# A change to a kernel

A Trainium2 kernel in raw Bass for eight cores. Each change is traced through the code before it is run; then its result is given, and at the end why.

## The inputs

From the reference program:

~~~python
kernel_name = 'mk_seq_preln_d1_jaxref_1024_8257ff'
def setup_inputs(seed: int = 0):
    np.random.seed(seed)
    _w = jnp.asarray
    def _L0_attn_setup():
        import jax, jax.numpy as jnp
        import numpy as np
        HEADS = 16
        DIM_HEAD = 64
        B, T, C = (4, 2048, 1024)
        def apply_rope(x):
            d = x.shape[-1]
            seq_len = x.shape[1]
            inv_freq = 1.0 / 10000.0 ** (jnp.arange(0, d, 2, dtype=jnp.float32) / d)
            pos = jnp.arange(seq_len, dtype=jnp.float32)
            ang = pos[:, None] * inv_freq[None, :]
            sin = jnp.sin(ang)[None]
            cos = jnp.cos(ang)[None]
            x1, x2 = (x[..., 0::2], x[..., 1::2])
            rot = jnp.stack([x1 * cos - x2 * sin, x1 * sin + x2 * cos], axis=-1)
            return rot.reshape(x.shape)
        key = jax.random.key(seed)
        ks = jax.random.split(key, 6)
        inner = HEADS * DIM_HEAD
        w = 0.02
        return {'x': jax.random.normal(ks[0], (B, T, C), dtype=jnp.float32), 'Wq': jax.random.normal(ks[1], (C, inner), dtype=jnp.float32) * w, 'Wk': jax.random.normal(ks[2], (C, inner), dtype=jnp.float32) * w, 'Wv': jax.random.normal(ks[3], (C, inner), dtype=jnp.float32) * w, 'Wo': jax.random.normal(ks[4], (inner, C), dtype=jnp.float32) * w, 'bo': jnp.zeros((C,), dtype=jnp.float32)}
    _L0_attn_in = _L0_attn_setup()
    def _L0_ffn_setup():
        import jax, jax.numpy as jnp
        import numpy as np
        DIM = 1024
        def _reference_tuple_inner(x, W_r, W_k, W_v, mu_r, mu_k):
            B, T, C = x.shape
            x_prev = jnp.concatenate([jnp.zeros((B, 1, C), x.dtype), x[:, :-1, :]], axis=1)
            xr = mu_r * x + (1.0 - mu_r) * x_prev
            xk = mu_k * x + (1.0 - mu_k) * x_prev
            r = jax.nn.sigmoid(jnp.einsum('btc,dc->btd', xr, W_r))
            k = jnp.einsum('btc,dc->btd', xk, W_k)
            k_act = jnp.square(jax.nn.relu(k))
            out = r * jnp.einsum('btc,dc->btd', k_act, W_v)
            new_state = x[:, -1, :]
            return (out, new_state)
        key = jax.random.key(seed)
        ks = jax.random.split(key, 6)
        B, T, C = (8, 2048, DIM)
        x = jax.random.normal(ks[0], (B, T, C), dtype=jnp.float32)
        s = 1.0 / np.sqrt(C)
        W_r = jax.random.uniform(ks[1], (C, C), jnp.float32, -s, s)
        W_k = jax.random.uniform(ks[2], (C, C), jnp.float32, -s, s)
        W_v = jax.random.uniform(ks[3], (C, C), jnp.float32, -s, s)
        mu_r = jax.random.uniform(ks[4], (C,), jnp.float32)
        mu_k = jax.random.uniform(ks[5], (C,), jnp.float32)
        return {'x': x, 'W_r': W_r, 'W_k': W_k, 'W_v': W_v, 'mu_r': mu_r, 'mu_k': mu_k}
    _L0_ffn_in = _L0_ffn_setup()
    _d = {
        "L0_attn_x": _L0_attn_in["x"],
        "L0_attn_Wq": _L0_attn_in["Wq"],
        "L0_attn_Wk": _L0_attn_in["Wk"],
        "L0_attn_Wv": _L0_attn_in["Wv"],
        "L0_attn_Wo": _L0_attn_in["Wo"],
        "L0_attn_bo": _L0_attn_in["bo"],
        "L0_ffn_W_r": _L0_ffn_in["W_r"],
        "L0_ffn_W_k": _L0_ffn_in["W_k"],
        "L0_ffn_W_v": _L0_ffn_in["W_v"],
        "L0_ffn_mu_r": _L0_ffn_in["mu_r"],
        "L0_ffn_mu_k": _L0_ffn_in["mu_k"],
    }
    _x0 = _d["L0_attn_x"]
    _d["L0_attn_x"] = jax.random.normal(jax.random.fold_in(jax.random.key(seed), 1), (8, 2048, 1024), dtype=_x0.dtype)
    del _x0
    return _d
~~~

## The kernel

This version passes the check below.

~~~python
import contextlib
import numpy as np
import ml_dtypes
import concourse.bass as bass
import concourse.mybir as mybir
from concourse.bass_utils import run_bass_kernel_spmd
F32 = mybir.dt.float32
BF16 = mybir.dt.bfloat16
AF = mybir.ActivationFunctionType
ALU = mybir.AluOpType
T, C, H, D = 2048, 1024, 16, 64
NP = H // 2
TT = T // 128
CC = C // 128
TCH = T // 512
BF = ml_dtypes.bfloat16
UNITS = [(p, ic) for p in range(NP) for ic in range(TCH)]
STEPS = [(p, ic, k) for p, ic in UNITS for k in range(4 * ic + 3)]
SP = 36
NS = len(STEPS)
U_FIRST = [SP * p + sum(4 * i + 3 for i in range(ic)) for p, ic in UNITS]
U_LAST = [U_FIRST[u] + 4 * ic + 2 for u, (p, ic) in enumerate(UNITS)]
DIAGONAL = [(0,), (1, 3), (2,)]
MASKED = [1, 3, 4]
def blocks(ic, k):
    if k < 3:
        return [(4 * ic + d, 384 if d == 3 else 0, 128 * d) for d in DIAGONAL[k]]
    return [(k - 3, 0, 0)]
def width(k):
    return 256 if k == 2 else 512
TR_AT = {0: (0,), 1: (1, 2)}
TR_AT.update({tt: (tt + 1,) for tt in range(2, TT - 1)})
GROUPS_AT = {4 * (g // 2) + 3 + g % 2: g for g in range(6)}
FILLERS, MATMULS, AFTER = [], [], []
for _p in range(NP):
    own = [("qk", _p, 6), ("qk", _p, 7)]
    ahead = [("qk", _p + 1, g) for g in range(6)]
    if _p < 4:
        late = [("v", 4 * _p + i, 1) for i in range(4)]
        FILLERS.append(own + late[:1] + ahead[:2] + late[1:2] + ahead[2:4] + late[2:3] + ahead[4:] + late[3:])
        MATMULS.append([4, 2, 2] + [4, 2, 2, 2, 2, 2, 2] + [4, 2, 2, 2, 3, 3, 2, 3, 3, 3, 3]
                       + [4, 2, 2, 2, 2, 3, 3, 2, 3, 3, 3, 3, 3, 3, 4])
        AFTER.append({})
    elif _p < NP - 1:
        FILLERS.append(own + ahead)
        MATMULS.append([4, 2, 2] + [3, 1, 1, 1, 1, 1, 0] + [4, 1, 1, 2, 0, 2, 2, 2, 2, 2, 2]
                       + [4, 1, 1, 2, 2, 2, 0, 2, 2, 2, 2, 2, 2, 2, 2])
        AFTER.append({})
    else:
        FILLERS.append(own + [("wo", i // 2, i % 2) for i in range(24)])
        MATMULS.append([4, 2, 2] + [4, 2, 2, 8, 8, 8, 8] + [8, 8, 8, 8, 7, 7, 6, 6, 6, 7, 6]
                       + [6, 6, 7, 6, 5, 5, 6, 5, 5, 6, 5, 5, 6, 5, 5])
        AFTER.append({15: [("t2", 0, 0)], 17: [("t2", 1, 0)], 19: [("t2", 2, 0)], 20: [("t2", 3, 0)]})
    assert sum(MATMULS[_p]) == 8 * len(FILLERS[_p]) and len(MATMULS[_p]) == SP
def pieces(p, s):
    lo = sum(MATMULS[p][:s])
    hi = lo + MATMULS[p][s]
    return [(i, max(lo, 8 * i) - 8 * i, min(hi, 8 * i + 8) - 8 * i) for i in range(lo // 8, (hi + 7) // 8)]
def finished(p, s):
    done = []
    for i, _, m1 in pieces(p, s):
        if m1 == 8:
            done += [FILLERS[p][i]] + AFTER[p].get(i, [])
    return done
SLOTS = [("qk", 0, g) for g in range(6)]
ROTATE_AT = {}
for _n in range(NS):
    for _user in finished(_n // SP, _n % SP):
        SLOTS.append(_user)
        if _user[0] == "qk":
            ROTATE_AT[_n + (7 if (_n + 7) % SP in (3, 9, 20, 35) else 6)] = _user[1:]
DIVIDE_AT = {U_LAST[u] + (1 if ic == 0 else 0): u for u, (p, ic) in enumerate(UNITS)}
SLOT = {user: i for i, user in enumerate(SLOTS)}
GROUPS = [("wo", i) for i in range(8)]
for _c in range(4):
    GROUPS += [(kind, 8 * _c + i) for kind in ("r", "k", "v") for i in range(8)]
def _rope_tables():
    inv = (1.0 / np.power(np.float32(10000.0),
                          np.arange(0, D, 2, dtype=np.float32) / np.float32(D)))
    pos = np.arange(T, dtype=np.float32)
    ang = pos[None, :] * inv[:, None]
    cos32 = np.cos(ang).astype(np.float32)
    sin32 = np.sin(ang).astype(np.float32)
    cos = np.tile(cos32, (4, 1))
    sgn = np.concatenate([-sin32, sin32], axis=0)
    sinp = np.tile(sgn, (2, 1))
    return cos.astype(BF), sinp.astype(BF)
def _build_nc():
    nc = bass.Bass("TRN2", target_bir_lowering=False)
    x_t = nc.dram_tensor("x", [T, C], F32, kind="ExternalInput")
    wq_t = nc.dram_tensor("wq", [NP, 128, C], F32, kind="ExternalInput")
    wk_t = nc.dram_tensor("wk", [NP, 128, C], F32, kind="ExternalInput")
    wv_t = nc.dram_tensor("wv", [2, C, 512], F32, kind="ExternalInput")
    wo_t = nc.dram_tensor("wo", [C, C], F32, kind="ExternalInput")
    bo_t = nc.dram_tensor("bo", [C], F32, kind="ExternalInput")
    wrt_t = nc.dram_tensor("wrt", [C, C], F32, kind="ExternalInput")
    wkt_t = nc.dram_tensor("wkt", [C, C], F32, kind="ExternalInput")
    wvt_t = nc.dram_tensor("wvt", [C, C], F32, kind="ExternalInput")
    mur_t = nc.dram_tensor("mur", [128, 8], F32, kind="ExternalInput")
    muk_t = nc.dram_tensor("muk", [128, 8], F32, kind="ExternalInput")
    out_t = nc.dram_tensor("out", [T, C], F32, kind="ExternalOutput")
    cos_np, sin_np = _rope_tables()
    cos_t = nc.inline_tensor(np.ascontiguousarray(cos_np), name="cost")
    sin_t = nc.inline_tensor(np.ascontiguousarray(sin_np), name="sint")
    id_t = nc.inline_tensor(np.eye(128, dtype=np.float32).astype(BF), name="idt")
    def sb(name, shape, dt, off):
        return nc.alloc_sbuf_tensor_at(name, shape, dt, offset=off)
    idb = sb("idb", [128, 128], BF16, 20480)
    murb = sb("murb", [128, 8], F32, 20736)
    mukb = sb("mukb", [128, 8], F32, 20768)
    st6 = sb("st6", [128, 48], F32, 20800)
    mv = sb("mv", [128, 32], F32, 20992)
    rstd = sb("rstd", [128, 16], F32, 21120)
    nbias = sb("nbias", [128, 16], F32, 21184)
    rcp = sb("rcp", [128, 16], F32, 21248)
    lnv = sb("lnv", [128, 16], F32, 21312)
    epsb = sb("epsb", [128, 1], F32, 21376)
    H1T, VS, QK, ROPE, EX, AO, WO, BO, AXA, SL = (22528, 55296, 88576, 113152, 129536, 141824, 174592,
                                                  190976, 195072, 219648)
    h1t = sb("h1t", [128, 16384], BF16, H1T)
    vsb = sb("vsb", [128, 16 * 1040], BF16, VS)
    kt = [sb(f"kt{b}", [128, 2048], BF16, QK + 12288 * b) for b in range(2)]
    qt = [sb(f"qt{b}", [128, 2048], BF16, QK + 12288 * b + 4096) for b in range(2)]
    cosb = sb("cosb", [128, 2048], BF16, ROPE)
    sinb = sb("sinb", [128, 2048], BF16, ROPE + 4096)
    qraw = [sb(f"qraw{k}", [128, 512], BF16, ROPE + 8192 + 1024 * k if k < 3 else QK + 2048 * k + 2048) for k in range(5)]
    swp = [sb(f"swp{k}", [128, 512], BF16, ROPE + 11264 + 1024 * k if k < 3 else QK + 2048 * k + 3072) for k in range(5)]
    qcos = sb("qcos", [128, 512], BF16, ROPE + 14336)
    er = [sb(f"er{k}", [128, 1024], BF16, EX + 2048 * k) for k in range(4)]
    em = [sb(f"em{k}", [128, 256], BF16, EX + 8192 + 512 * k) for k in range(4)]
    aoi = [sb(f"aoi{k}", [128, 512], BF16, EX + 10240 + 1024 * k) for k in range(2)]
    ao = sb("ao", [128, 16384], BF16, AO)
    wo = sb("wosb", [128, 8192], BF16, WO)
    bob = sb("bob", [128, 1024], F32, BO)
    wk = [sb(f"wk{b}", [128, 1024], BF16, SL + 4096 * b) for b in range(2)]
    wq = [sb(f"wq{b}", [128, 1024], BF16, SL + 4096 * b + 2048) for b in range(2)]
    ax = ([sb(f"ax{i}", [128, 1024], F32, AXA + 4096 * i) for i in range(6)]
          + [sb("ax6", [128, 1024], F32, QK + 20480)]
          + [sb(f"ax{7 + i}", [128, 1024], F32, H1T + 4096 * i) for i in range(4)]
          + [sb(f"ax{11 + i}", [128, 1024], F32, ROPE + 4096 * i) for i in range(4)]
          + [sb("ax15", [128, 1024], F32, QK + 12288)])
    xring = [sb(f"xri{i}", [128, 1024], F32, AO + 4096 * i) for i in range(4)]
    hscr = [sb(f"hs{k}", [128, 1024], BF16, AO + 16384 + 2048 * k) for k in range(3)]
    wv = sb("wvsb", [128, 8192], BF16, WO)
    wr = sb("wrsb", [128, 8192], BF16, H1T + 16384)
    hT = [sb("hta", [128, 8 * 514], BF16, SL), sb("htb", [128, 8 * 514], BF16, AO)]
    xr = sb("xr", [128, 4096], BF16, QK)
    h2m = [sb(f"h2m{k}", [128, 1024], BF16, QK + 8192 + 2048 * k) for k in range(2)]
    wkt = sb("wktsb", [128, 8192], BF16, VS)
    wvt = sb("wvtsb", [128, 8192], BF16, VS + 16384)
    xk = sb("xk", [128, 4096], BF16, EX)
    vtmp = [sb(f"vtmp{k}", [128, 512], F32, EX + 8192 + 2048 * k) for k in range(2)]
    rsb = sb("rsb", [128, 4096], BF16, AO + 8224)
    ka = sb("ka", [128, 4096], BF16, AO + 16416)
    ktmp = [sb(f"ktmp{k}", [128, 512], BF16, AO + 24608 + 1024 * k) for k in range(4)]
    dmix = sb("dmix", [128, 4096], BF16, WO)
    def x_tile(j):
        return ax[j] if j < 7 else xring[(j - 7) % 4]
    psS = [nc.alloc_psum_tensor(f"psS{k}", [128, 1024], F32) for k in range(2)]
    psO = nc.alloc_psum_tensor("psO", [128, 1024], F32)
    psP = [nc.alloc_psum_tensor(f"psP{k}", [128, 512], F32) for k in range(2)]
    def ring6(m):
        m %= 6
        ps = (psS[0], psS[1], psO)[m // 2]
        return ps[:, 512 * (m % 2):512 * (m % 2) + 512]
    def v_dst(tt, half):
        return bass.AP(vsb, 1040 * tt + 520 * half, [[16640, 128], [130, 4], [65, 2], [1, 64]])
    def ring4(i):
        return psS[i // 2 % 2][:, 512 * (i % 2):512 * (i % 2) + 512]
    def h_now(c, cb):
        return hT[c % 2][:, 514 * cb + 2:514 * cb + 514]
    def h_prev(c, cb):
        return hT[c % 2][:, 514 * cb + 1:514 * cb + 513]
    def h_col(t, col):
        return bass.AP(t, col, [[8 * 514, 128], [514, 8], [1, 1]])
    with contextlib.ExitStack() as stack:
        def sem(name):
            return stack.enter_context(nc.semaphore(name))
        s_id, s_rot, s_mu, s_bo = sem("s_id"), sem("s_rot"), sem("s_mu"), sem("s_bo")
        s_x0 = [sem(f"s_x0{i}") for i in range(7)]
        s_xl = [sem(f"s_xl{i}") for i in range(4)]
        s_wv, s_wqk, s_wo, s_wr, s_wkt, s_wvt = ([sem("s_wv0"), sem("s_wv1")], [sem("s_wqk0"), sem("s_wqk1")], sem("s_wo"), sem("s_wr"),
                                                 sem("s_wkt"), sem("s_wvt"))
        s_ao = [sem("s_ao0"), sem("s_ao1")]
        s_swp = [sem(f"s_swp{k}") for k in range(5)]
        s_ax = [sem(f"s_ax{i}") for i in range(TT)]
        s_out = sem("s_out")
        s_ones, s_msk, s_bias, s_add = sem("s_ones"), sem("s_msk"), sem("s_bias"), sem("s_add")
        s_tr, s_vmm, s_pmm, s_sc, s_pv, s_od = (sem("s_tr"), sem("s_vmm"), sem("s_pmm"), sem("s_sc"),
                                                sem("s_pv"), sem("s_od"))
        s_cmm, s_t2 = sem("s_cmm"), sem("s_t2")
        s_ln, s_rs, s_rs2 = sem("s_ln"), sem("s_rs"), sem("s_rs2")
        s_h1, s_tev, s_vev, s_exp = sem("s_h1"), sem("s_tev"), sem("s_vev"), sem("s_exp")
        s_h2, s_t2ev, s_sg, s_rl, s_kr = sem("s_h2"), sem("s_t2ev"), sem("s_sg"), sem("s_rl"), sem("s_kr")
        s_eps, s_nb, s_nb2 = sem("s_eps"), sem("s_nb"), sem("s_nb2")
        s_self, s_mv, s_pev, s_rope, s_on = sem("s_self"), sem("s_mv"), sem("s_pev"), sem("s_rope"), sem("s_on")
        s_res, s_mv2, s_xr, s_xk, s_v1, s_fin = (sem("s_res"), sem("s_mv2"), sem("s_xr"), sem("s_xk"),
                                                 sem("s_v1"), sem("s_fin"))
        s_hc, s_vd, s_df = sem("s_hc"), sem("s_vd"), sem("s_df")
        blk = stack.enter_context(nc.Block())
        def pe(t):
            def transpose_tile(bank, src):
                for k in range(8):
                    ins = t.matmul(bank[:, 64 * k:64 * k + 64].bitcast(BF16), src[:, 128 * k:128 * (k + 1)],
                                   idb[:, :], start=(k == 0), stop=(k == 7), is_transpose=True)
                return ins
            def first_transpose(j):
                t.wait_ge(s_h1, j + 1)
                if j >= 2:
                    t.wait_ge(s_tev, j - 1)
                transpose_tile(psO[:, 512 * (j % 2):512 * (j % 2) + 512], hscr[j % 3]).then_inc(s_tr, 1)
            def slot_bank(i):
                if i >= 2:
                    t.wait_ge(s_pev, i - 1)
                return psP[i % 2]
            def project(p, g, cb0, cb1):
                i = SLOT[("qk", p, g)]
                bank = slot_bank(i) if cb0 == 0 else psP[i % 2]
                w, tch = (wk, wq)[g % 2][p % 2], g // 2
                if g == 0 and cb0 == 0:
                    t.wait_ge(s_wqk[p % 2], 32 * (p // 2 + 1))
                for cb in range(cb0, cb1):
                    ins = t.matmul(bank[:, :], w[:, 128 * cb:128 * cb + 128],
                                   h1t[:, 2048 * cb + 512 * tch:2048 * cb + 512 * tch + 512],
                                   start=(cb == 0), stop=(cb == CC - 1))
                if cb1 == CC:
                    ins.then_inc(s_pmm, 1)
            def value_project(bank, tt, half, cb0, cb1):
                for cb in range(cb0, cb1):
                    ins = t.matmul(bank, h1t[:, 2048 * cb + 128 * tt:2048 * cb + 128 * tt + 128],
                                   wv[:, 1024 * cb + 512 * half:1024 * cb + 512 * half + 512],
                                   start=(cb == 0), stop=(cb == CC - 1))
                return ins
            def out_project(bank, tt, half, cb0, cb1):
                for cb in range(cb0, cb1):
                    ins = t.matmul(bank, ao[:, 2048 * cb + 128 * tt:2048 * cb + 128 * tt + 128],
                                   wo[:, 1024 * cb + 512 * half:1024 * cb + 512 * half + 512],
                                   start=(cb == 0), stop=(cb == CC - 1))
                return ins
            t.wait_ge(s_id, 16)
            for tt in range(TT):
                for j in TR_AT.get(tt, ()):
                    first_transpose(j)
                t.wait_ge(s_tev, tt + 1)
                if tt == 0:
                    t.wait_ge(s_wv[0], 8 * 16)
                if tt >= 4:
                    t.wait_ge((s_vev, s_vd)[tt % 2], tt // 2 - 1)
                value_project(ring4(tt), tt, 0, 0, CC).then_inc(s_vmm, 1)
                if tt in GROUPS_AT:
                    project(0, GROUPS_AT[tt], 0, CC)
            def scores(n):
                p, ic, k = STEPS[n]
                if k == 0:
                    t.wait_ge(s_rope, 8 * p + 2 * ic + 2)
                if n < 2:
                    t.wait_ge(s_vev, 7 + n)
                    t.wait_ge(s_vd, 7 + n)
                else:
                    t.wait_ge(s_exp, n - 1)
                for J, c0, r0 in blocks(ic, k):
                    for h in range(2):
                        ins = t.matmul(psS[n % 2][:, 512 * h + c0:512 * h + c0 + 512 - r0],
                                       kt[p % 2][64 * h:64 * h + 64, 128 * J:128 * J + 128],
                                       qt[p % 2][64 * h:64 * h + 64, 512 * ic + r0:512 * ic + 512],
                                       start=True, stop=True)
                ins.then_inc(s_sc, 1)
            def values(p, J, h, b, weights, first, final):
                return t.matmul(psO[:, 512 * h + 65 * b:512 * h + 65 * b + 65], weights,
                                vsb[:, 1040 * J + 130 * p + 64 * h:1040 * J + 130 * p + 64 * h + 65],
                                start=first, stop=final, skip_group_check=True)
            def masked_values(n):
                p, ic, k = STEPS[n]
                t.wait_ge(s_msk, 4 * (TCH * p + ic) + MASKED[k])
                for d in DIAGONAL[k]:
                    for h in range(2):
                        ins = values(p, 4 * ic + d, h, d, em[d][:, 128 * h:128 * h + 128], False, ic == 0 and d < 3)
                if k == 2 and ic == 0:
                    ins.then_inc(s_od, 1)
                return ins
            def open_values(n):
                p, ic, k = STEPS[n]
                u = TCH * p + ic
                if k == 0 and u >= 1:
                    t.wait_ge(s_on, u)
                final = n == U_LAST[u]
                for h in range(2):
                    for J, c0, r0 in blocks(ic, k):
                        for b in range(r0 // 128 + (1 if k < 3 else 0), 4):
                            e0 = 512 * h + c0 + 128 * b - r0
                            ins = values(p, J, h, b, er[n % 4][:, e0:e0 + 128], k == 0 and b == 1, final)
                return ins
            def filler(p, s):
                for i, m0, m1 in pieces(p, s):
                    kind, a, half = FILLERS[p][i]
                    slot = SLOT[kind, a, half]
                    if kind == "qk":
                        project(a, half, m0, m1)
                    elif kind == "v":
                        bank = slot_bank(slot) if m0 == 0 else psP[slot % 2]
                        if a == 0 and m0 == 0:
                            t.wait_ge(s_wv[1], 8 * 16)
                        ins = value_project(bank[:, :], a, half, m0, m1)
                        if m1 == CC:
                            ins.then_inc(s_pmm, 1)
                    else:
                        bank = slot_bank(slot) if m0 == 0 else psP[slot % 2]
                        if half == 0 and a % 4 == 0 and m0 == 0:
                            t.wait_ge(s_ao[a // 4 % 2], 16 * (15 + a // 8))
                            t.wait_ge(s_wo, 8 * 16)
                        ins = out_project(bank[:, :], a, half, m0, m1)
                        if m1 == CC:
                            ins.then_inc(s_pmm, 1)
                    for other, u, _ in AFTER[p].get(i, []) if m1 == CC else []:
                        bank = slot_bank(SLOT["t2", u, 0])
                        t.wait_ge(s_h2, u + 1)
                        transpose_tile(bank, h2m[u % 2]).then_inc(s_pmm, 1)
            t.wait_ge(s_ones, 1)
            scores(0)
            scores(1)
            for n in range(NS):
                p, ic, k = STEPS[n]
                if n + 2 < NS:
                    scores(n + 2)
                if n == SP * 4:
                    t.wait_ge(s_pev, SLOT["v", 15, 1] + 1)
                if n >= 1 and STEPS[n - 1][2] < 3:
                    masked_values(n - 1)
                if k == 0:
                    filler(p, n - SP * p)
                t.wait_ge(s_exp, n + 1)
                open_values(n).then_inc(s_pv, 1)
                if k != 0:
                    filler(p, n - SP * p)
            t.wait_ge(s_exp, NS)
            for m in range(4):
                out_project(ring6(m), 12 + m // 2, m % 2, 0, CC - 1)
            t.wait_ge(s_ao[1], 16 * 16)
            for m in range(8):
                if m == 4:
                    t.wait_ge(s_on, 32)
                if m >= 6:
                    t.wait_ge(s_res, m - 5)
                out_project(ring6(m), 12 + m // 2, m % 2, CC - 1 if m < 4 else 0, CC).then_inc(s_cmm, 1)
            def second_transpose(a):
                e = a - 4
                t.wait_ge(s_h2, a + 1)
                if e >= 2:
                    t.wait_ge(s_t2ev, e - 1)
                transpose_tile(psP[e % 2], h2m[a % 2]).then_inc(s_t2, 1)
            t.wait_ge(s_wr, 8 * 16)
            for m in range(8, len(GROUPS)):
                kind, i = GROUPS[m]
                c, g = divmod(i, 8)
                before, j = GROUPS[m - 6]
                t.wait_ge({"wo": s_res, "r": s_sg, "k": s_rl, "v": s_v1}[before], j + 1)
                if kind == "r":
                    if g == 0:
                        t.wait_ge(s_xr, 8 * (c + 1))
                    tt, half = divmod(g, 2)
                    for cb in range(CC):
                        ins = t.matmul(ring6(m), xr[:, 512 * cb + 128 * tt:512 * cb + 128 * tt + 128],
                                       wr[:, 1024 * cb + 512 * half:1024 * cb + 512 * half + 512],
                                       start=(cb == 0), stop=(cb == CC - 1))
                elif kind == "k":
                    if g == 0:
                        t.wait_ge(s_xk, 8 * (c + 1))
                        t.wait_ge(s_wkt, 8 * 16)
                    for cb in range(CC):
                        ins = t.matmul(ring6(m), wkt[:, 1024 * cb + 128 * g:1024 * cb + 128 * g + 128],
                                       xk[:, 512 * cb:512 * cb + 512], start=(cb == 0), stop=(cb == CC - 1))
                else:
                    if g == 0:
                        t.wait_ge(s_kr, 8 * c + CC - 1)
                        t.wait_ge(s_wvt, 8 * 16)
                    tt, half = divmod(g, 2)
                    for dk in range(CC - 1 if g < 2 else CC):
                        ins = t.matmul(ring6(m), ka[:, 512 * dk + 128 * tt:512 * dk + 128 * tt + 128],
                                       wvt[:, 1024 * dk + 512 * half:1024 * dk + 512 * half + 512],
                                       start=(dk == 0), stop=(dk == CC - 1))
                    if g == 0:
                        continue
                    if g == 1:
                        t.wait_ge(s_kr, 8 * c + CC)
                        for half in range(2):
                            ins = t.matmul(ring6(m - 1 + half), ka[:, 512 * (CC - 1):512 * (CC - 1) + 128],
                                           wvt[:, 1024 * (CC - 1) + 512 * half:1024 * (CC - 1) + 512 * half + 512],
                                           start=False, stop=True)
                            if half == 0:
                                ins.then_inc(s_cmm, 1)
                ins.then_inc(s_cmm, 1)
                at = m - 8 - 24 * c
                if c == 0 and at in (2, 4, 6, 8):
                    second_transpose(4 + at // 2 - 1)
                if c < 2 and at in (18, 20, 21, 22):
                    second_transpose(4 * c + 8 + (18, 20, 21, 22).index(at))
        def act(a):
            a.dma_start(idb[:, :], id_t.ap()).then_inc(s_id, 16)
            def first_norm(j):
                a.wait_ge(s_nb, j + 1)
                if j >= 3:
                    a.wait_ge(s_tr, j - 2)
                a.activation(hscr[j % 3][:, :], x_tile(j)[:, :], AF.Identity,
                             scale=rstd[:, j:j + 1], bias=nbias[:, j:j + 1]).then_inc(s_h1, 1)
            def first_evacuate(j):
                a.wait_ge(s_tr, j + 1)
                a.copy(bass.AP(h1t, 128 * j, [[16384, 128], [2048, 8], [1, 128]]),
                       psO[:, 512 * (j % 2):512 * (j % 2) + 512].bitcast(BF16).rearrange("p (a b) -> p a b", a=8)
                       ).then_inc(s_tev, 1)
            def deviation(i, n, s_in, got, s_done):
                a.wait_ge(s_in, got)
                a.activation(lnv[:, i:i + n], mv[:, 2 * i + 1:2 * i + 2 * n:2], AF.Ln,
                             bias=epsb[:, 0:1]).then_inc(s_ln, 1)
                made[0] += 1
                a.wait_ge(s_ln, made[0])
                a.activation(rstd[:, i:i + n], lnv[:, i:i + n], AF.Exp, scale=-0.5).then_inc(s_done, 1)
            made = [0]
            a.preload_act_table_set("natural_log_exp_and_others")
            a.wait_ge(s_eps, 1)
            deviation(0, 1, s_mv, 1, s_rs)
            for j in range(2):
                deviation(j + 1, 1, s_mv, j + 2, s_rs)
                first_norm(j)
            def first_row(j):
                first_evacuate(j)
                if j + 3 < TT:
                    deviation(j + 3, 1, s_mv, j + 4, s_rs)
                if j + 2 < TT:
                    first_norm(j + 2)
            for tt in range(TT):
                for j in TR_AT.get(tt, ()):
                    first_row(j)
                if tt == 3:
                    a.dma_start(cosb[:, :], cos_t.ap()).then_inc(s_rot, 16)
                    a.dma_start(sinb[:, :], sin_t.ap()).then_inc(s_rot, 16)
                if tt % 2 == 0:
                    a.wait_ge(s_vmm, tt + 1)
                    a.copy(v_dst(tt, 0), ring4(tt).rearrange("p (a b c) -> p a b c", a=4, b=2)).then_inc(s_vev, 1)
            NORM_AT = (20, 21, 24, 26, 33, 34)
            def second_norm(i):
                a.wait_ge(s_nb2, i // 4 + 1)
                if i < 2:
                    a.wait_ge(s_sc, SP * (NP - 1))
                elif i < 6:
                    a.wait_ge(s_pmm, SLOT[("t2", i - 2, 0)] + 1)
                else:
                    a.wait_ge(s_t2, i - 5)
                a.activation(h2m[i % 2][:, :], ax[i][:, :], AF.Identity,
                             scale=rstd[:, i:i + 1], bias=nbias[:, i:i + 1]).then_inc(s_h2, 1)
            for n, (p, ic, k) in enumerate(STEPS):
                w = width(k)
                a.wait_ge(s_sc, n + 1)
                if n >= 4:
                    a.wait_ge(s_pv, n - 3)
                    pp, pic, pk = STEPS[n - 4]
                    if pk < 3:
                        a.wait_ge(s_msk, 4 * (TCH * pp + pic) + MASKED[pk])
                a.activation(er[n % 4][:, :].rearrange("p (a b) -> p a b", a=2)[:, :, 0:w],
                             psS[n % 2][:, :].rearrange("p (a b) -> p a b", a=2)[:, :, 0:w],
                             AF.Exp, scale=0.125).then_inc(s_exp, 1)
                last = n - SP * (NP - 1)
                if last == 17:
                    deviation(0, 4, s_mv2, 4, s_rs2)
                if last == 28:
                    deviation(4, 4, s_mv2, 8, s_rs2)
                if last in NORM_AT:
                    second_norm(NORM_AT.index(last))
            def second_evacuate(i):
                c, e = i // 4, i - 4
                a.wait_ge(s_t2, e + 1)
                if c >= 2 and i % 4 == 0:
                    a.wait_ge(s_xk, 8 * (c - 1))
                    a.wait_ge(s_hc, c)
                a.copy(bass.AP(hT[c % 2], 2 + 128 * (i % 4), [[8 * 514, 128], [514, 8], [1, 128]]),
                       psP[e % 2][:, :].bitcast(BF16).rearrange("p (a b) -> p a b", a=8)).then_inc(s_t2ev, 1)
            for c in range(4):
                base = 8 + 24 * c
                if c < 3:
                    a.preload_act_table_set("sigmoid_and_others")
                for i in range(8):
                    m = base + i
                    a.wait_ge(s_cmm, m + 1)
                    if c >= 1:
                        a.wait_ge(s_v1, 8 * (c - 1) + i + 1)
                    a.activation(rsb[:, 512 * i:512 * i + 512], ring6(m), AF.Sigmoid).then_inc(s_sg, 1)
                    if c == 0 and i in (2, 4, 6):
                        second_evacuate(4 + i // 2 - 1)
                        if i < 6:
                            second_norm(6 + i // 2 - 1)
                for i in range(8):
                    m = base + 8 + i
                    e = 8 * c + i
                    a.wait_ge(s_cmm, m + 1)
                    if c >= 1 and i == 0:
                        a.wait_ge(s_cmm, base)
                    if e >= 4:
                        a.wait_ge(s_kr, e - 3)
                    a.activation(ktmp[i % 4][:, :], ring6(m), AF.Relu).then_inc(s_rl, 1)
                    a.wait_ge(s_rl, e + 1)
                    a.activation(ka[:, 512 * i:512 * i + 512], ktmp[i % 4][:, :], AF.Square).then_inc(s_kr, 1)
                    if c == 0 and i == 0:
                        second_evacuate(7)
                if c < 2:
                    i = 4 * c + 8
                    a.preload_act_table_set("natural_log_exp_and_others")
                    deviation(i, 4, s_mv2, i + 4, s_rs2)
                    second_norm(i)
                    second_norm(i + 1)
                    second_evacuate(i)
                    second_norm(i + 2)
                    second_evacuate(i + 1)
                    second_norm(i + 3)
                    second_evacuate(i + 2)
                    second_evacuate(i + 3)
        def dve(v):
            count = [0]
            def chain(ins):
                ins.then_inc(s_self, 1)
                count[0] += 1
                v.wait_ge(s_self, count[0])
            def norm_stats(i, src, s_done):
                k = i % 4
                v.bn_stats(st6[:, 12 * k:12 * k + 6], src[:, 0:512]).then_inc(s_self, 1)
                count[0] += 1
                chain(v.bn_stats(st6[:, 12 * k + 6:12 * k + 12], src[:, 512:1024]))
                v.bn_aggr(mv[:, 2 * i:2 * i + 2], st6[:, 12 * k:12 * k + 12]).then_inc(s_done, 1)
            def row_shift(i, n, s_in, got, s_done):
                v.wait_ge(s_in, got)
                v.scalar_tensor_tensor(nbias[:, i:i + n], mv[:, 2 * i:2 * i + 2 * n:2], -1.0, rstd[:, i:i + n],
                                       ALU.mult, ALU.mult).then_inc(s_done, 1)
            def project_evacuate(p, g):
                i = SLOT["qk", p, g]
                v.wait_ge(s_pmm, i + 1)
                v.tensor_copy(qraw[(8 * p + g) % 5][:, :], psP[i % 2][:, :]).then_inc(s_pev, 1)
            def rotate(p, g):
                e = 8 * p + g
                tch = g // 2
                cols = slice(512 * tch, 512 * tch + 512)
                qr, sw = qraw[e % 5], swp[e % 5]
                v.wait_ge(s_pev, SLOT["qk", p, g] + 1)
                if e >= 1:
                    v.wait_ge(s_rope, e)
                v.tensor_mul(qcos[:, :], qr[:, :], cosb[:, cols]).then_inc(s_self, 1)
                count[0] += 1
                v.wait_ge(s_swp[e % 5], 64 * (e // 5 + 1))
                chain(v.tensor_mul(sw[:, :], sw[:, :], sinb[:, cols]))
                v.tensor_add((kt, qt)[g % 2][p % 2][:, cols], qcos[:, :], sw[:, :]).then_inc(s_rope, 1)
            def value_evacuate(tt):
                v.wait_ge(s_vmm, tt + 1)
                v.tensor_copy(v_dst(tt, 0), ring4(tt).rearrange("p (a b c) -> p a b c", a=4, b=2)).then_inc(s_vd, 1)
            v.memset(epsb[:, :], 1e-5).then_inc(s_eps, 1)
            for j in range(TT):
                if j < 7:
                    v.wait_ge(s_x0[j], 16)
                else:
                    v.wait_ge(s_xl[(j - 7) % 4], 16 * ((j - 7) // 4 + 1))
                norm_stats(j, x_tile(j), s_mv)
                if j >= 1:
                    row_shift(j - 1, 1, s_rs, j, s_nb)
                if j >= 5 and j % 2 == 1:
                    value_evacuate(j - 4)
                if j - 4 in GROUPS_AT:
                    project_evacuate(0, GROUPS_AT[j - 4])
                if j == 12:
                    v.wait_ge(s_rot, 2 * 16)
                if j in (12, 13):
                    rotate(0, j - 12)
            row_shift(TT - 1, 1, s_rs, TT, s_nb)
            value_evacuate(13)
            project_evacuate(0, 5)
            rotate(0, 2)
            value_evacuate(15)
            for g in range(3, 6):
                rotate(0, g)
            def normalise(u):
                p, ic = UNITS[u]
                if ic == 0:
                    v.wait_ge(s_od, p + 1)
                else:
                    v.wait_ge(s_pv, U_LAST[u] + 1)
                rc = rcp[:, 8 * (u % 2):8 * (u % 2) + 8]
                chain(v.reciprocal(rc.rearrange("p (a b) -> p a b", a=2),
                                   bass.AP(psO, 64, [[1024, 128], [448, 2], [65, 4]])))
                if u >= 2:
                    v.wait_ge(s_ao[u % 2], 16 * (u // 2))
                v.tensor_mul(bass.AP(aoi[u % 2], 0, [[512, 128], [64, 2], [128, 4], [1, 64]]),
                             bass.AP(psO, 0, [[1024, 128], [513, 2], [65, 4], [1, 64]]),
                             bass.AP(rcp, 8 * (u % 2), [[16, 128], [4, 2], [1, 4], [0, 64]])).then_inc(s_on, 1)
            def evacuate(kind, a, half):
                i = SLOT[kind, a, half]
                if kind == "qk":
                    project_evacuate(a, half)
                elif kind == "v":
                    v.wait_ge(s_pmm, i + 1)
                    v.tensor_copy(v_dst(a, half), psP[i % 2][:, :].rearrange("p (a b c) -> p a b c", a=4, b=2)
                                  ).then_inc(s_pev, 1)
                elif kind == "wo":
                    v.wait_ge(s_pmm, i + 1)
                    if a >= 10:
                        v.wait_ge(s_bias, a - 9)
                    xs = ax[a][:, 512 * half:512 * half + 512]
                    v.tensor_add(xs, xs, psP[i % 2][:, :]).then_inc(s_pev, 1)
                else:
                    v.wait_ge(s_pmm, i + 1)
                    v.tensor_copy(bass.AP(hT[0], 2 + 128 * a, [[8 * 514, 128], [514, 8], [1, 128]]),
                                  psP[i % 2][:, :].bitcast(BF16).rearrange("p (a b) -> p a b", a=8)
                                  ).then_inc(s_pev, 1)
            def tile_stats(a):
                if a < 12:
                    v.wait_ge(s_pev, SLOT["wo", a, 1] + 1)
                else:
                    v.wait_ge(s_res, 2 * (a - 12) + 2)
                norm_stats(a, ax[a], s_mv2)
            def difference(c, cb):
                dst = vsb[:, 1040 * (8 + cb):1040 * (8 + cb) + 512] if c == 0 else dmix[:, 512 * cb:512 * cb + 512]
                v.tensor_sub(dst, h_now(c, cb), h_prev(c, cb)).then_inc(s_df, 1)
            def mix(c, cb, mu, dst, s_done):
                src = vsb[:, 1040 * (8 + cb):1040 * (8 + cb) + 512] if c == 0 else dmix[:, 512 * cb:512 * cb + 512]
                v.wait_ge(s_df, CC * c + cb + 1)
                v.scalar_tensor_tensor(dst[:, 512 * cb:512 * cb + 512], src,
                                       mu[:, cb:cb + 1], h_prev(c, cb), ALU.mult, ALU.add).then_inc(s_done, 1)
            def receptance_mix(c, cbs):
                for cb in cbs:
                    if cb == 0:
                        difference(c, 0)
                    if cb + 1 < CC:
                        difference(c, cb + 1)
                    mix(c, cb, murb, xr, s_xr)
            BIAS_AT = {19: 7, 23: 8, 26: 9}
            STATS_AT = {8: 0, 10: 1, 12: 2, 14: 3, 18: 4, 20: 5, 24: 6, 25: 7}
            MIX_AT = {30: (0, 1), 31: (2,), 32: (3, 4), 33: (5,), 34: (6,), 35: (7,)}
            def last_pair(s):
                if s == 5:
                    v.memset(h_col(hT[0], 1), 0.0).then_inc(s_hc, 1)
                if s in STATS_AT:
                    tile_stats(STATS_AT[s])
                if s == 17:
                    row_shift(0, 4, s_rs2, 1, s_nb2)
                if s == 27:
                    row_shift(4, 4, s_rs2, 2, s_nb2)
                if s in MIX_AT:
                    if s == 30:
                        v.wait_ge(s_mu, 2 * 16)
                        v.wait_ge(s_hc, 1)
                        v.wait_ge(s_pev, SLOT["t2", 3, 0] + 1)
                    receptance_mix(0, MIX_AT[s])
            def bias(a):
                if a >= 7:
                    v.wait_ge(s_ax[a], 16)
                v.wait_ge(s_bo, 16)
                chain(v.tensor_add(ax[a][:, :], ax[a][:, :], bob[:, :]))
            for n, (p, ic, k) in enumerate(STEPS):
                s = n - SP * p
                if s == 3:
                    normalise(TCH * p)
                elif n in U_LAST and ic > 0:
                    normalise(TCH * p + ic)
                for kind, a, half in finished(p, s):
                    evacuate(kind, a, half)
                if n in ROTATE_AT:
                    rotate(*ROTATE_AT[n])
                if p == NP - 1 and s in BIAS_AT:
                    bias(BIAS_AT[s])
                if p < NP - 1 and s == 28:
                    bias(p)
                if p == NP - 1:
                    last_pair(s)
            def residual(m):
                a, half = 12 + m // 2, m % 2
                v.wait_ge(s_cmm, m + 1)
                v.wait_ge(s_bias, a - 9)
                xs = ax[a][:, 512 * half:512 * half + 512]
                v.tensor_add(xs, xs, ring6(m)).then_inc(s_res, 1)
            v.wait_ge(s_pv, NS)
            for i in range(CC):
                mix(0, i, mukb, xk, s_xk)
                residual(i)
            for a in range(8, 16):
                tile_stats(a)
            for c in range(4):
                base = 8 + 24 * c
                if c < 3:
                    v.wait_ge(s_t2ev, 4 * (c + 1))
                    v.tensor_copy(h_col(hT[(c + 1) % 2], 1), h_col(hT[c % 2], 513)).then_inc(s_hc, 1)
                    v.wait_ge(s_hc, c + 2)
                    v.wait_ge(s_cmm, base + 8)
                    receptance_mix(c + 1, range(CC))
                if c < 2:
                    row_shift(4 * c + 8, 4, s_rs2, c + 3, s_nb2)
                for i in range(8):
                    m, e = base + 16 + i, 8 * c + i
                    v.wait_ge(s_cmm, m + 1)
                    v.wait_ge(s_sg, e + 1)
                    if e >= 26:
                        v.wait_ge(s_fin, e - 25)
                    elif e >= 2:
                        v.wait_ge(s_add, e - 1)
                    v.tensor_mul(vtmp[i % 2][:, :], ring6(m), rsb[:, 512 * i:512 * i + 512]).then_inc(s_v1, 1)
                    if c < 3:
                        mix(c + 1, i, mukb, xk, s_xk)
                    else:
                        a, half = 12 + i // 2, i % 2
                        xs = ax[a][:, 512 * half:512 * half + 512]
                        v.wait_ge(s_v1, e + 1)
                        v.tensor_add(xs, xs, vtmp[i % 2][:, :]).then_inc(s_fin, 1)
        def pool(g):
            def load(dst, src, cb, s_w):
                g.dma_start(dst[:, 1024 * cb:1024 * (cb + 1)], src[128 * cb:128 * (cb + 1), :]).then_inc(s_w, 16)
            def load_slice(p, dst, src):
                g.dma_start(dst[p % 2][:, :], src[p, :, :]).then_inc(s_wqk[p % 2], 16)
            def load_values(half):
                for cb in range(CC):
                    g.dma_start(wv[:, 1024 * cb + 512 * half:1024 * cb + 512 * half + 512],
                                wv_t[half, 128 * cb:128 * (cb + 1), :]).then_inc(s_wv[half], 16)
            load_values(0)
            load_slice(0, wk, wk_t)
            load_slice(0, wq, wq_t)
            g.memset(bass.AP(vsb, 64, [[16640, 128], [130, 128], [1, 1]]), 1.0).then_inc(s_ones, 1)
            g.wait_ge(s_h1, TT - 1)
            load_values(1)
            load_slice(1, wk, wk_t)
            load_slice(1, wq, wq_t)
            def bias(a):
                g.wait_ge(s_ax[a], 16)
                g.tensor_add(ax[a][:, :], ax[a][:, :], bob[:, :]).then_inc(s_bias, 1)
            WO_AT = (16, 19, 20, 23, 24, 25, 26, 27)
            for u, (p, ic) in enumerate(UNITS):
                for k in range(3):
                    n = U_FIRST[u] + k
                    g.wait_ge(s_exp, n + 1)
                    if u >= 1:
                        g.wait_ge(s_pv, U_FIRST[u - 1] + k + 2)
                    for d in DIAGONAL[k]:
                        c0 = 384 if d == 3 else 0
                        g.affine_select(em[d][:, :].rearrange("p (a b) -> p a b", a=2),
                                        er[n % 4][:, :].rearrange("p (a b) -> p a b", a=2)[:, :, c0:c0 + 128],
                                        [[0, 2], [1, 128]], ALU.is_ge, 0.0, base=0, channel_multiplier=-1
                                        ).then_inc(s_msk, 1)
                if ic in (1, 2) and p < NP - 2:
                    g.wait_ge(s_pmm, SLOT["qk", p, 7] + 1)
                    load_slice(p + 2, (wk, wq)[ic - 1], (wk_t, wq_t)[ic - 1])
                if u in WO_AT:
                    g.wait_ge(s_pmm, SLOT["v", 15, 1] + 1)
                    load(wo, wo_t, WO_AT.index(u), s_wo)
                if ic == 2 and p == NP - 1:
                    g.wait_ge(s_pmm, SLOT["qk", p, 7] + 1)
                    for cb in range(CC):
                        load(wr, wrt_t, cb, s_wr)
            for a in range(10, 15):
                bias(a)
            g.wait_ge(s_pv, NS)
            for cb in range(CC):
                load(wkt, wkt_t, cb, s_wkt)
            bias(15)
            g.wait_ge(s_xk, CC)
            for cb in range(CC):
                load(wvt, wvt_t, cb, s_wvt)
            for e in range(24):
                a, half = e // 2, e % 2
                xs = ax[a][:, 512 * half:512 * half + 512]
                g.wait_ge(s_v1, e + 1)
                g.tensor_add(xs, xs, vtmp[e % 2][:, :]).then_inc(s_add, 1)
        def sync(sy):
            def swap(e):
                p, g = divmod(e, 8)
                sy.wait_ge(s_pev, SLOT["qk", p, g] + 1)
                if e >= 5:
                    sy.wait_ge(s_rope, e - 4)
                for d0, s0 in ((0, 32), (32, 0), (64, 96), (96, 64)):
                    sy.dma_start(swp[e % 5][d0:d0 + 32, :], qraw[e % 5][s0:s0 + 32, :]).then_inc(s_swp[e % 5], 16)
            for j in range(TT):
                if j < 7:
                    if j >= 2:
                        sy.wait_ge(s_x0[j - 2], 16)
                    sy.dma_start(ax[j][:, :], x_t[128 * j:128 * (j + 1), :]).then_inc(s_x0[j], 16)
                    continue
                if j >= 11:
                    sy.wait_ge(s_h1, j - 3)
                sy.dma_start(xring[(j - 7) % 4][:, :], x_t[128 * j:128 * (j + 1), :]).then_inc(s_xl[(j - 7) % 4], 16)
                if j in (11, 15):
                    swap((j - 11) // 2)
                    swap((j - 11) // 2 + 1)
            def reload(a):
                sy.dma_start(ax[a][:, :], x_t[128 * a:128 * (a + 1), :]).then_inc(s_ax[a], 16)
            def unit_move(u):
                p, ic = UNITS[u]
                sy.wait_ge(s_on, u + 1)
                sy.dma_start_transpose(
                    ao[:, 2048 * p + 512 * ic:2048 * p + 512 * ic + 512].rearrange("p (a b) -> p a b", a=4),
                    aoi[u % 2][:, :]).then_inc(s_ao[u % 2], 16)
            swap(4)
            swap(5)
            for n, (p, ic, k) in enumerate(STEPS):
                for kind, a, g in finished(p, n - SP * p):
                    if kind == "qk":
                        swap(8 * a + g)
                if n in DIVIDE_AT:
                    unit_move(DIVIDE_AT[n])
                if n == 15:
                    sy.dma_start(bob[:, :], bass.AP(bo_t, 0, [[0, 128], [1, 1024]])).then_inc(s_bo, 16)
                if n == SP:
                    sy.dma_start(murb[:, :], mur_t[:, :]).then_inc(s_mu, 16)
                    sy.dma_start(mukb[:, :], muk_t[:, :]).then_inc(s_mu, 16)
                if n == SP * (NP - 1) + 5:
                    sy.wait_ge(s_pmm, SLOT["qk", 7, 7] + 1)
                    for a in range(7, 11):
                        reload(a)
                if n == SP * (NP - 1) + 13:
                    sy.wait_ge(s_rope, 64)
                    for a in range(11, 15):
                        reload(a)
            sy.wait_ge(s_sc, NS)
            reload(15)
            for a in range(TT):
                if a < 12:
                    sy.wait_ge(s_add, 2 * a + 2)
                else:
                    sy.wait_ge(s_fin, 2 * (a - 12) + 2)
                sy.dma_start(out_t[128 * a:128 * (a + 1), :], ax[a][:, :]).then_inc(s_out, 16)
            sy.wait_ge(s_out, 16 * TT)
        blk.tensor(pe)
        blk.scalar(act)
        blk.vector(dve)
        blk.gpsimd(pool)
        blk.sync(sync)
    return nc
_PERM = np.concatenate(
    [64 * h + np.concatenate([np.arange(0, 64, 2), np.arange(1, 64, 2)])
     for h in range(H)])
def _by_pair(w):
    return np.ascontiguousarray(w.reshape(CC, 128, NP, 128).transpose(2, 1, 0, 3).reshape(NP, 128, C))
def kernel(L0_attn_x, L0_attn_Wq, L0_attn_Wk, L0_attn_Wv, L0_attn_Wo, L0_attn_bo,
           L0_ffn_W_r, L0_ffn_W_k, L0_ffn_W_v, L0_ffn_mu_r, L0_ffn_mu_k):
    x = np.ascontiguousarray(np.asarray(L0_attn_x, dtype=np.float32))
    wq = _by_pair(np.asarray(L0_attn_Wq, dtype=np.float32)[:, _PERM])
    wk = _by_pair(np.asarray(L0_attn_Wk, dtype=np.float32)[:, _PERM])
    wv = np.ascontiguousarray(np.asarray(L0_attn_Wv, dtype=np.float32).reshape(C, 2, 512).transpose(1, 0, 2))
    wo = np.ascontiguousarray(np.asarray(L0_attn_Wo, dtype=np.float32))
    bo = np.ascontiguousarray(np.asarray(L0_attn_bo, dtype=np.float32))
    wrt = np.ascontiguousarray(np.asarray(L0_ffn_W_r, dtype=np.float32).T)
    wkt = np.ascontiguousarray(np.asarray(L0_ffn_W_k, dtype=np.float32).T)
    wvt = np.ascontiguousarray(np.asarray(L0_ffn_W_v, dtype=np.float32).T)
    mur = np.ascontiguousarray(np.asarray(L0_ffn_mu_r, dtype=np.float32).reshape(8, 128).T)
    muk = np.ascontiguousarray(np.asarray(L0_ffn_mu_k, dtype=np.float32).reshape(8, 128).T)
    nc = _build_nc()
    in_maps = []
    for b in range(8):
        in_maps.append({"x": np.ascontiguousarray(x[b]), "wq": wq, "wk": wk,
                        "wv": wv, "wo": wo, "bo": bo, "wrt": wrt, "wkt": wkt,
                        "wvt": wvt, "mur": mur, "muk": muk})
    res = run_bass_kernel_spmd(nc, in_maps, core_ids=list(range(8)))
    return np.stack([r["out"] for r in res.results], axis=0)
~~~

## The check

Each version is built for the chip and then run in the instruction-level simulator with its race detector on. The run must end, and the outputs must be finite and agree with the reference within bounds. A version can fail by a data race, a semaphore race, a deadlock, NaN or inf, wrong values, a read of memory that it has not written, or a refusal by the build. The simulator fills memory that was never written with NaN and refuses most reads of bytes that still belong to an earlier tile.

## Change 1, to the kernel above

~~~diff
--- before.py
+++ after.py
@@ -48,8 +48,8 @@
         AFTER.append({})
     else:
         FILLERS.append(own + [("wo", i // 2, i % 2) for i in range(24)])
-        MATMULS.append([4, 2, 2] + [4, 2, 2, 8, 8, 8, 8] + [8, 8, 8, 8, 7, 7, 6, 6, 6, 7, 6]
-                       + [6, 6, 7, 6, 5, 5, 6, 5, 5, 6, 5, 5, 6, 5, 5])
+        MATMULS.append([4, 1, 1] + [4, 2, 2, 2, 8, 8, 8] + [8, 8, 8, 8, 8, 8, 7, 7, 7, 7, 7]
+                       + [7, 7, 7, 6, 5, 5, 6, 5, 5, 6, 5, 5, 6, 5, 5])
         AFTER.append({15: [("t2", 0, 0)], 17: [("t2", 1, 0)], 19: [("t2", 2, 0)], 20: [("t2", 3, 0)]})
     assert sum(MATMULS[_p]) == 8 * len(FILLERS[_p]) and len(MATMULS[_p]) == SP
 def pieces(p, s):
@@ -801,7 +801,7 @@
                 if n == SP:
                     sy.dma_start(murb[:, :], mur_t[:, :]).then_inc(s_mu, 16)
                     sy.dma_start(mukb[:, :], muk_t[:, :]).then_inc(s_mu, 16)
-                if n == SP * (NP - 1) + 5:
+                if n == SP * (NP - 1) + 6:
                     sy.wait_ge(s_pmm, SLOT["qk", 7, 7] + 1)
                     for a in range(7, 11):
                         reload(a)
~~~

### Trace

1. Hunk one rewrites `MATMULS[7]`, the share of filler matmuls in each step of the last pair. It moves the finish steps of `("qk",7,6)`, `("qk",7,7)` and the `wo` and `t2` users, and so `SLOTS`, `ROTATE_AT`, the psP evacuations and swaps. Hunk two moves the `reload(7..10)` block on the sync queue from step 5 to step 6; it touches ax7..ax10 (over h1t) and `s_ax`.

2. Is the list legal? The sums are 6, 34, 83 and 85, so 208 = 8·26, and the lengths 3+7+11+15 give 36. The assert holds.

3. Running totals were 4, 6, 8, 12, 14, 16, 24, ... and are now 4, 5, 6, 10, 12, 14, 16, 24, 32, 40, 48, ... So (7,6) finishes at s=3 instead of 2, and (7,7) at s=6 instead of 5. From s=23 the totals match the old ones (144).

4. Rotations: for s=3, 3+7=10 is not in the set, giving s=9. For s=6, 13 is not in it, giving s=12. Scores of ic=3 start at s=21, are issued at s=19 and wait for `s_rope` 64, set at s=12. The sync wait `s_rope, 64` at s=13 has its rotation at s=12, and `swap(63)` is issued at s=6. No cycle appears.

5. Could `tile_stats` wait on the Vector queue's own later evacuation? `wo(a,1)` ends at s=8, 10, 12, 14, 17, 19, 21, 23 for a=0..7; `STATS_AT` asks at 8, 10, 12, 14, 18, 20, 24, 25, and evacuations precede `last_pair(s)`. Each is in time. `wo(7,0)`, `wo(8,0)`, `wo(9,0)` finish at 22, 25, 28, after the biases at 19, 23, 26.

6. ao inputs: `wo(0,0)` starts at s=7 and needs `s_ao[0]` 240, from `unit_move(28)` at s=3. There `swap(62)` now comes first, but it needs only the s=3 evacuation, which does not wait on that move. `wo(4,0)` starts at s=15, after the move at s=9. `t2` 0..3 still finish at s=21, 23, 26, 28, with `second_norm` calls at 20, 21, 24, 26.

7. Moved reload: ax7..ax10 overlay the first 16384 bytes of h1t. `sy.wait_ge(s_pmm, SLOT["qk", 7, 7] + 1)` still guards it, and that projection is the last h1t reader. This closes.

8. Other writers over memory that (7,7) reads must be checked, since its end moved. Its weights are `wq[1]`, at SL+6144..8191. `hT[0]` also starts at SL and holds 8·514 bf16, 8224 bytes. Which instruction writes hT[0] first? `if s == 5: v.memset(h_col(hT[0], 1), 0.0).then_inc(s_hc, 1)`.

9. `h_col(hT[0], 1)` names elements 514·cb+1, bytes 1028·cb+2: 2, 1030, 2058, 3086, 4114, 5142, 6170, 7198, on all 128 partitions. The last two lie in `wq[1]`, at offsets 26 and 1054. Each chunk is 256 bytes, so they fall in chunks cb=0 and cb=4, both stationary reads... in `project` `w[:, 128 * cb:128 * cb + 128]` is the operand read by TensorE.

10. When are those read? By the new pieces of filler 1: s=3 runs cb 0–1, s=4 cb 2–3, s=5 cb 4–5, s=6 cb 6–7. `s_pmm` rises for it only at s=6.

11. What does the Vector queue wait on before the memset? Formerly `evacuate("qk",7,7)` ran at s=5 before `last_pair(5)`, and its `v.wait_ge(s_pmm, i + 1)` followed all reads. Now `finished(7,5)` is empty. At s=3 `normalise(28)` waits `s_od`, raised before the filler, and `evacuate("qk",7,6)` waits for filler 0's last matmul, issued before filler 1's cb=0. At s=4 nothing waits. At s=5 `rotate(7,5)` waits `s_pev`, `s_rope` and `s_swp`, none of which follows filler 1.

12. Does another wait order it indirectly? The swap DMAs for e=61 depend on an evacuation from pair 6, and `s_ao[0]` in `normalise(28)` on unit 26. None reaches (7,7)'s matmuls. The Trainium skill's architecture overview states that engines run in parallel and meet only through semaphores, so the memset is unordered with the reads of chunks 0 and 4. The wk[1] bytes 4114 and 5142 are safe behind filler 0's `s_pmm`.

13. Weighing: deadlock, slot and reload questions close. The memset into `wq[1]` against unfinished TensorE reads has no ordering line, whatever the timing. Zeroed weights would be a possible later effect; the detector should name the unordered write first. A data race is forecast.

Verdict before the run: it fails with a data race (chance of passing: 4 in 100).

### Result

The version failed with a data race.

~~~text
RaceCondition: Single-core race (core 0)
WRITE(hta_114) without proper synchronization with prior op READ(wq1_88) which is PE instruction #3389, but this WRITE is only synchronized with PE instructions through #3388.
Prior Instruction I-4331 :  PE Matmult out=[dt.float32@psP1_set:[[512, 128], [1, 512]]] in=[dt.bfloat16@h1t_53_set+1536:[[16384, 128], [1, 512]], dt.bfloat16@wq1_88_set:[[1024, 128], [1, 128]]] start_tensor_calc=True stop_tensor_calc=False tile_size=(128, 128) tile_position=(0, 0) 
Current Instruction I-8421 : DVE Memset out=[dt.bfloat16@hta_114_set+1:[[4112, 128], [514, 8]]] mode=Const constant=0  update:S[s_hc]++1
~~~

## Trying a fix

Steps 8 to 11 of the trace found this fault: the WRITE of hta_114 is the Vector memset of `h_col(hT[0], 1)` at step 5, and PE instruction #3389 is a `wq1_88` read by `("qk",7,7)`, whose `s_pmm` count comes only at step 6.

~~~diff
--- before.py
+++ after.py
@@ -631,5 +631,5 @@
             MIX_AT = {30: (0, 1), 31: (2,), 32: (3, 4), 33: (5,), 34: (6,), 35: (7,)}
             def last_pair(s):
-                if s == 5:
+                if s == 6:
                     v.memset(h_col(hT[0], 1), 0.0).then_inc(s_hc, 1)
                 if s in STATS_AT:
~~~

At step 6 the Vector queue runs `evacuate("qk", 7, 7)` before `last_pair(6)`, and its wait on `s_pmm` follows every matmul that reads `wq[1]`; the older weights in the overlay are read earlier. `s_hc` still reaches 1 well before its wait at step 30, so no deadlock arises. The recounted stats, norm and move steps stay in order. What is left is a second race hidden behind the first, which seems unlikely. Chance of passing: 93 in 100.

The patched version passed the check.

The run confirms that this write was the only fault the check met, on the schedule that includes the moved reload; the patched version was not run on a chip. The patch cures it: the count for `("qk", 7, 7)` now comes before the memset on the Vector queue. It keeps the whole change and gives up only the memset's earlier place. Any later step before the wait at `s == 30` would order the write equally.

## Why change 1 failed

A write must be ordered after every read of the bytes it overlays, and engines meet only at semaphores, as the Trainium skill's architecture overview says. Before the change the protection was borrowed: `("qk",7,7)` ended at s=5, so the `v.wait_ge(s_pmm, i + 1)` of its evacuation stood ahead of `last_pair(5)`. On a chip an early memset would zero weights, so harm is possible; not run.

The trace in hindsight. The forecast was right, and by the true cause. Steps 8 to 11 decided it, and the message bears out step 11's bound on what the Vector queue knows of the Tensor queue.

Step 1 claims too much: the `t2` users keep their finish steps (21, 23, 26 and 28, as step 6 finds), and `SLOTS` is unchanged, since the users still finish in the same order. Neither error bears on the race.

One sentence is loose: step 6 says that `swap(62)` "needs only the s=3 evacuation", but it also waits for `s_rope` 58, which the rotation of `("qk",7,1)` gives in pair 6, so the conclusion stands. The patched version's pass settles the doubts of steps 4 to 7 in the simulator, since the list and the moved reload stay in it.

To carry over. When a change moves the step at which a projection finishes, look for writes pinned to a fixed step number into buffers that overlay anything it reads, and check that a wait for its last read still comes before them on the writer's queue.
